# A change to a kernel

A Trainium2 kernel in raw Bass. Each change is traced through the code before it is run; then its result is given, and at the end why.

## The inputs

From the reference program:

~~~python
kernel_name = 'mk_dlrm_tower_d1_rec_r8_8f63c8'
~~~

The reference program's inputs, by name, type and shape:

~~~text
r_dense_features: float32 [2048, 128]
ids: int32 [2048, 26]
tbl_0: float32 [1250, 128]
tbl_1: float32 [1000, 128]
tbl_2: float32 [1250, 128]
tbl_3: float32 [12500, 128]
tbl_4: float32 [1250, 128]
tbl_5: float32 [1000, 128]
tbl_6: float32 [125000, 128]
tbl_7: float32 [1000, 128]
tbl_8: float32 [1250, 128]
tbl_9: float32 [1000, 128]
tbl_10: float32 [12500, 128]
tbl_11: float32 [1250, 128]
tbl_12: float32 [1250, 128]
tbl_13: float32 [1250, 128]
tbl_14: float32 [1250, 128]
tbl_15: float32 [1250, 128]
tbl_16: float32 [1250, 128]
tbl_17: float32 [1000, 128]
tbl_18: float32 [1250, 128]
tbl_19: float32 [1250, 128]
tbl_20: float32 [1000, 128]
tbl_21: float32 [1250, 128]
tbl_22: float32 [1000, 128]
tbl_23: float32 [12500, 128]
tbl_24: float32 [1000, 128]
tbl_25: float32 [1000, 128]
W_top1: float32 [607, 512]
b_top1: float32 [512]
W_top2: float32 [512, 256]
b_top2: float32 [256]
W_top3: float32 [256, 1]
~~~

## The kernel

This version passes the check below. Parts that the changes do not touch are left out, as marked.

~~~python
from contextlib import ExitStack
import numpy as np
import concourse.bass as bass
from concourse import mybir
F32, F32R, I32 = mybir.dt.float32, mybir.dt.float32r, mybir.dt.int32
ALU = mybir.AluOpType
RELU, ABS = mybir.ActivationFunctionType.Relu, mybir.ActivationFunctionType.Abs
P = 128
BATCH, D, FEATURES = 2048, 128, 26
TILES = BATCH // P
PER_BLOCK = 4
BLOCKS = TILES // PER_BLOCK
LAST = BLOCKS - 1
COLS = PER_BLOCK * P
PER_HALF = 2
HALF_COLS = PER_HALF * P
VECTORS = FEATURES + 1
REACH = (VECTORS - 1) // 2
# ... lines 19 to 42 stand in the diff
SQUARE = AT_ONCE * VECTORS
HALF_P = P // AT_ONCE
SPAN = P // IN_QUAD
LOADED = VECTORS + SPAN
PER_BANK = 8
FILLS = QUADS // PER_BANK
WRAPPED = VECTORS + REACH
F_PER_K = P // REACH
K_PAIRS = F_PER_K * REACH
K_TILES = 1 + PAIRS // K_PAIRS
PAIR_SLICES = K_TILES - 1
# ... lines 54 to 79 stand in the diff
    place, n = (chunks_before(s) + part[0]) % HOT_PLACES, len(part)
    first = min(n, HOT_PLACES - place)
    return [run for run in ((part[0], first, place), (part[0] + first, n - first, 0)) if run[1]]
def by_act(half):
    s, h = divmod(half, 2)
    return h == 1 and s in ACT_HOTS
def hots_by_act(half):
    return sum(by_act(i) for i in range(half + 1))
def hots_by_dve(half):
    return half + 1 - hots_by_act(half)
def free_places(half):
    if HALF_ENDS[half] <= HOT_PLACES:
        return 0
    last_read = HALF_ENDS[half] - 1 - HOT_PLACES
    return 1 + next(i for i, end in enumerate(HALF_ENDS) if last_read < end)
def look_steps(half):
    s, h = divmod(half, 2)
    part = list(halves(s)[h])
    return [("look", s, part[:2]), ("look", s, part[2:])]
# ... lines 99 to 101 left out
def matmuls(step):
    return 2 * len(step[2]) if step[0] == "look" else 2
def merge(looks, outs, spread):
    at = [(spread * (i + 0.5) / len(looks), 0, i) for i in range(len(looks))]
    at += [((i + 0.5) / len(outs), 1, i) for i in range(len(outs))]
    return [(looks, outs)[which][i] for _, which, i in sorted(at)]
def work_after(t):
    m, u = divmod(t, PER_BLOCK)
    if m == LAST:
# ... lines 111 to 124 stand in the diff
    if t == TILES - 2:
# ... lines 126 to 139 stand in the diff
        elif step[0] == "product" and step[3] == (K_TILES if step[2] in FIRST else LAYER1) - 1:
            ends.append(("out", step[1], step[2]))
    return ends
ENDS = [done_in(steps) for steps in STEPS]
def looks_in(t):
    return [end[1] for end in ENDS[t] if end[0] == "look"]
def moves_by(t):
# ... lines 147 to 154 stand in the diff
    return cut
def out_number(v, i):
    return v * OUTS + i
def part_of(t):
    h = next(h for h, (first, tiles) in enumerate(STORED) if first <= t < first + tiles)
    return h, t - STORED[h][0]
def unit_parts(v):
    return [h for h, (first, _) in enumerate(STORED) if unit_of(first)[0] == v]
def unit_of(t):
    m, u = divmod(t, PER_BLOCK)
    v = next(v for v, (of, a, b) in enumerate(UNITS) if of == m and a <= u * P < b)
# ... lines 166 to 168 left out
def pair_rows():
    at = {}
    for a in range(VECTORS):
        for b in range(a + 1, VECTORS):
            at[a, b] = D + len(at)
    rows = []
    for f in range(VECTORS):
        for k in range(1, REACH + 1):
            pair = SLOT_VECTORS[f], SLOT_VECTORS[(f + k) % VECTORS]
            rows.append(at[min(pair), max(pair)])
    return rows
def build(nc, dense, ids, ids_by_feature, tables, W1, b1, W2, b2, W3, y):
    with ExitStack() as ctx:
        def sb(name, shape, dt=F32):
            return ctx.enter_context(nc.sbuf_tensor(name, shape, dt))
        def sem(name):
# ... lines 185 to 196 stand in the diff
            low_table.append(sb(f"low_table{i}", shape, F32R))
            high_table.append(sb(f"high_table{i}", shape, F32R))
        table_parts = [high_table, low_table]
        one_hot = sb("one_hot", [P, HOT_PLACES, COLS], F32R)
        chunk_row = {c: sb(f"chunk_row{c}", [P, c]) for c in sorted(set(CHUNKS))}
        identity = sb("identity", [P, P])
        ones = sb("ones", [P, 1])
        first_use = sb("first_use", [P, 1])
        looked_up = sb("looked_up", [P, LOOK_PLACES, COLS])
        all_combined = sb("all_combined", [P, P * VECTORS + LOADED - SQUARE])
        combined = all_combined[:, 0:P * VECTORS].rearrange("d (p v) -> d p v", v=VECTORS)
        all_dots = sb("all_dots", [P, SQUARE * PER_HALF * QUADS])
        with nc.sbuf_tensor("dense_cols", [P, 2, COLS], F32) as dense_cols:
            pass
        low_dense = sb("low_dense", [P, 2, COLS], F32R)
        high_dense = sb("high_dense", [P, COLS], F32R)
        with nc.sbuf_tensor("pairs", [P, PAIR_SLICES, COLS], F32) as pairs:
            pass
        low_pairs = sb("low_pairs", [P, PAIR_SLICES, COLS], F32R)
        high_pairs = sb("high_pairs", [P, PAIR_SLICES, COLS], F32R)
        with nc.sbuf_tensor("w1_again", [P, H1], F32) as w1_again:
            pass
        hidden1 = sb("hidden1", [P, LAYER1, COLS])
        hidden2 = sb("hidden2", [P, LAYER2, PER_BLOCK, P])
        with nc.sbuf_tensor("w1", [P, K_TILES, H1], F32) as w1:
            pass
        low_w1 = sb("low_w1", [P, K_TILES, H1], F32R)
        high_w1 = sb("high_w1", [P, K_TILES, H1], F32R)
        w1_parts = [high_w1, low_w1]
        pairs_parts = [high_pairs, low_pairs]
        w2 = sb("w2", [P, LAYER1, H2])
        w3 = sb("w3", [P, LAYER2])
        bias1 = sb("bias1", [P, LAYER1])
        bias2 = sb("bias2", [P, LAYER2])
        y_sb = sb("y_sb", [P, TILES])
        block_scratch = [nc.dram_tensor(f"block_scratch{i}", (P, WRAPPED, PER_HALF * QUADS), F32).ap() for i in range(2)]
        last_scratch = [nc.dram_tensor(f"last_scratch{i}", (P, WRAPPED, STORED[2 * LAST + i][1] * QUADS), F32).ap()
                        for i in range(len(STORED) - 2 * LAST)]
        short_bank = [bank(f"short_bank{i}") for i in range(SHORT_BANKS)]
        look_bank = [bank(f"look_bank{i}") for i in range(LOOK_BANKS)]
        out_bank = [bank(f"out_bank{i}") for i in range(OUT_BANKS)]
        ids_loaded = sem("ids_loaded")
        spread_loaded = [sem(f"spread_loaded{i}") for i in range(ID_PLACES)]
        table_loaded = [sem(f"table_loaded{i}") for i in range(TABLE_PLACES)]
        table_high = sem("table_high")
        table_split = sem("table_split")
        weights_loaded = sem("weights_loaded")
        weights_folded = sem("weights_folded")
        weights_high = sem("weights_high")
        weights_split = sem("weights_split")
        weights_whole = sem("weights_whole")
        inputs_high = sem("inputs_high")
# ... lines 249 to 255 stand in the diff
        act_hot_ready = sem("act_hot_ready")
        ones_ready = sem("ones_ready")
        half_done = sem("half_done")
        look_copied = sem("look_copied")
        look_moved = sem("look_moved")
        turned_done = sem("turned_done")
        even_copied = sem("even_copied")
        odd_copied = sem("odd_copied")
        dense_copied = sem("dense_copied")
        dots_done = sem("dots_done")
        dots_copied = sem("dots_copied")
        out_done = sem("out_done")
        out_copied = sem("out_copied")
        late_copied = sem("late_copied")
        scratch_stored = [sem(f"scratch_stored{i}") for i in range(5)]
        pairs_loaded = [sem(f"pairs_loaded{i}") for i in range(4)]
        y_stored = sem("y_stored")
# ... lines 273 to 285 stand in the diff
            return scratch_stored[2 + h - 2 * LAST], STORES * 16
        def loaded(v):
            return pairs_loaded[max(0, v - LAST + 1)], PAIR_LOADS * len(unit_parts(v)) * 16 * (v + 1 if v < LAST else 1)
        def copied(n):
            return (out_copied, n + 1) if n < LAST * OUTS else (late_copied, n + 1 - LAST * OUTS)
        def dots_of(h):
            first, tiles = STORED[h]
            at = first % PER_HALF * SQUARE * QUADS
            return all_dots[:, at:at + SQUARE * tiles * QUADS].rearrange("p (c q) -> p c q", c=SQUARE)
# ... lines 295 to 299 left out
        def scratch_of(h):
            return block_scratch[h % 2] if h < 2 * LAST else last_scratch[h - 2 * LAST]
        def store_dots(h, j):
            to, of = scratch_of(h)[j * SPAN:(j + 1) * SPAN], dots_of(h)
            row, c = j // AT_ONCE * HALF_P + j % AT_ONCE * VECTORS, j % AT_ONCE * VECTORS
            return [(to[:, 1:VECTORS, :], of[row:row + SPAN, c + 1:c + VECTORS, :]),
                    (to[:, VECTORS:WRAPPED, :], of[row:row + SPAN, c:c + REACH, :])]
        def load_pairs(v, h, k, j):
            first, tiles = STORED[h]
            u = first - UNITS[v][0] * PER_BLOCK - UNITS[v][1] // P
            to = pairs[0:K_PAIRS, k, UNITS[v][1]:UNITS[v][2]].rearrange("p (j q) -> p j q", j=IN_QUAD)
            step = WRAPPED + 1
            at = step * F_PER_K * k + 1
            of = scratch_of(h)[j * SPAN:(j + 1) * SPAN].rearrange("f g q -> (f g) q")[at:at + step * F_PER_K]
            of = of.rearrange("(f k) q -> f k q", k=step)[:, 0:REACH]
            return to[:, j, u * QUADS:(u + tiles) * QUADS], of
        def bias_and_place(v, i):
            m, a, b = UNITS[v]
            of = out_bank[out_number(v, i) % OUT_BANKS]
# ... lines 319 to 324 left out
        def result_and_place(v):
            m, a, b = UNITS[v]
            return (y_sb[:, m * PER_BLOCK + a // P:m * PER_BLOCK + b // P],
                    out_bank[out_number(v, THIRD) % OUT_BANKS][:, a // P:b // P])
        @block.sync
        def _(sp):
            def load_dense(m):
                if m > 1:
                    sp.wait_ge(out_done, out_number(m - 2, LAYER1))
# ... lines 334 to 348 stand in the diff
                    if by_act(2 * s + 1):
                        sp.wait_ge(act_hot_ready, hots_by_act(2 * s + 1))
                    load_ids(s + ID_PLACES)
                if s + TABLE_PLACES < LOOKS:
                    sp.wait_ge(half_done, 2 * (s + 1))
                    load_table(s + TABLE_PLACES)
            def load_weights():
                sp.dma_start(w1[:, 0, :], W1[0:D, :]).then_inc(weights_loaded, 16)
                sp.dma_start(w1_again[:], W1[D + PAIRS:D + PAIRS + D, :]).then_inc(weights_loaded, 16)
                sp.dma_start(w1[0:K_PAIRS, 1:K_TILES, :],
                             W1[D:D + PAIRS, :].rearrange("(k p) n -> p k n", p=K_PAIRS)).then_inc(weights_loaded, 16)
                sp.dma_start(w2[:], W2.rearrange("(k p) n -> p k n", p=P)).then_inc(weights_loaded, 16)
                with nc.allow_non_contiguous_dma(reason="a few hundred words of biases, once"):
                    sp.dma_start(w3[:], W3.rearrange("(k p) o -> p (k o)", p=P)).then_inc(weights_loaded, 16)
                    sp.dma_start(bias1[:], b1.rearrange("(k p) -> p k", p=P)).then_inc(weights_loaded, 16)
                    sp.dma_start(bias2[:], b2.rearrange("(k p) -> p k", p=P)).then_inc(weights_loaded, 16)
            def store_part(h, samples):
                sp.wait_ge(dots_copied, sum(STORED[h]) * FILLS)
                if h > 1 and h % 2 == 0 and h < 2 * LAST:
                    sp.wait_ge(*loaded(h // 2 - 1))
                for j in samples:
                    for to, of in store_dots(h, j):
                        sp.dma_start(to, of).then_inc(part_stored(h)[0], 16)
            def load_part(h, samples):
                v = unit_of(STORED[h][0])[0]
                sp.wait_ge(*part_stored(h))
                if v > 0:
                    sp.wait_ge(out_done, out_number(UNITS[v][0] - 1, LAYER1))
                for j in samples:
                    for k in range(PAIR_SLICES):
                        to, of = load_pairs(v, h, k, j)
                        sp.dma_start(to, of).then_inc(loaded(v)[0], 16)
            sp.dma_start(all_ids[:], ids_by_tile).then_inc(ids_loaded, 16)
            for s in range(ID_PLACES):
                load_ids(s)
                load_table(s)
            for s in range(ID_PLACES, TABLE_PLACES):
# ... lines 386 to 392 stand in the diff
                looks = looks_in(t)
                last = t == TILES - 1
                ends = [h for h, part in enumerate(STORED) if t + 1 == sum(part)]
                for h in ends:
                    store_part(h, range(IN_QUAD // 2) if last else range(IN_QUAD))
                for h in ends:
                    if h % 2 == 1 or h >= 2 * LAST:
                        load_part(h, range(IN_QUAD // 2) if last else range(IN_QUAD))
                for s in looks:
                    load_ahead(s)
                if u == PER_BLOCK - 2 and m < LAST:
# ... lines 404 to 406 left out
                if u == PER_BLOCK - 2 and m > 0 and m + 1 < BLOCKS:
                    load_dense(m + 1)
            sp.wait_ge(*copied(LAST * OUTS - 1))
            sp.wait_ge(*copied(len(UNITS) * OUTS - 1))
            sp.dma_start(y.rearrange("(p t) o -> p (t o)", t=TILES), y_sb[:]).then_inc(y_stored, 16)
            sp.wait_ge(y_stored, 16)
# ... lines 413 to 423 stand in the diff
            for c in chunk_row:
                nc.gpsimd.iota(chunk_row[c][:], pattern=[[1, c]], base=0, channel_multiplier=c,
                               allow_small_or_imprecise_dtypes=True).then_inc(constants_ready, 1)
            pool.wait_ge(identity_cleared, 1)
            nc.gpsimd.affine_select(out=identity[:], in_=identity[:], compare_op=ALU.not_equal, fill=1.0, base=0,
                                    pattern=[[-1, P]], channel_multiplier=1).then_inc(constants_ready, 1)
            pool.wait_ge(ids_loaded, 16)
# ... lines 431 to 442 stand in the diff
                    pe.wait_ge(table_split, s + 1)
                h = int(chunks[0] >= c_all // 2)
                if by_act(2 * s + h):
                    pe.wait_ge(act_hot_ready, hots_by_act(2 * s + h))
                else:
                    pe.wait_ge(one_hot_ready, hots_by_dve(2 * s + h))
                for c in chunks:
                    for part in (HIGH, LOW):
                        last = nc.tensor.matmul(look_bank[s % LOOK_BANKS][:], table_parts[part][s % TABLE_PLACES][0:ROWS_K, c, :],
                                                one_hot[0:ROWS_K, (chunks_before(s) + c) % HOT_PLACES, :],
                                                start=(c == 0 and part == HIGH), stop=(c == c_all - 1 and part == LOW))
                if chunks[-1] in (c_all // 2 - 1, c_all - 1):
                    last.then_inc(half_done, 1)
            def out_use(v, i):
                return out_bank[out_number(v, i) % OUT_BANKS]
            def wait_for_bank(v, i):
                if out_number(v, i) >= OUT_BANKS:
                    pe.wait_ge(*copied(out_number(v, i) - OUT_BANKS))
            def product(v, i, k):
# ... lines 462 to 465 left out
                if i in FIRST:
                    rows_k, last_k = (P if k == 0 else K_PAIRS), K_TILES - 1
                    if m < LAST:
# ... lines 469 to 473 left out
                        for weight, of in PART_PAIRS:
                            last = nc.tensor.matmul(out, w1_parts[weight][0:rows_k, k, i * P:(i + 1) * P], of_parts[of],
                                                    start=(k == 0 and weight == of), stop=(k == last_k and weight == LOW))
                    else:
# ... lines 478 to 483 left out
                        last = nc.tensor.matmul(out, w1[0:rows_k, k, i * P:(i + 1) * P], of, start=(k == 0), stop=(k == last_k))
                else:
                    o, last_k = i - LAYER1, LAYER1 - 1
                    pe.wait_ge(*copied(out_number(v, k)))
                    last = nc.tensor.matmul(out, w2[:, k, o * P:(o + 1) * P], hidden1[:, k, a:b], start=(k == 0),
                                            stop=(k == last_k))
                if k == last_k:
                    last.then_inc(out_done, 1)
            def third(v):
                m, a, b = UNITS[v]
                wait_for_bank(v, THIRD)
                pe.wait_ge(*copied(out_number(v, THIRD) - 1))
                for u in range(a // P, b // P):
                    for k in range(LAYER2):
                        last = nc.tensor.matmul(out_use(v, THIRD)[:, u:u + 1], hidden2[:, k, u, :], w3[:, k:k + 1],
# ... lines 499 to 516 stand in the diff
                    for q in range(PER_BANK):
                        for j in range(0, IN_QUAD, AT_ONCE):
                            at = ((b * PER_BANK + q) * IN_QUAD + j) * VECTORS
                            row = j // AT_ONCE * HALF_P
                            last = nc.tensor.matmul(fill_bank(b)[row:row + LOADED, q * SQUARE:(q + 1) * SQUARE],
                                                    all_combined[:, at:at + LOADED], all_combined[:, at:at + SQUARE],
                                                    start=True, stop=True)
                    last.then_inc(dots_done, 1)
            def work(steps):
                for kind, *of in steps:
                    if kind == "look":
                        look_up(*of)
                    elif kind == "product":
                        product(*of)
                    elif kind == "third":
# ... lines 532 to 534 left out
            work(START)
            for t in range(TILES):
                dot_tile(t)
                work(STEPS[t])
        @block.scalar
        def _(act):
# ... lines 541 to 547 stand in the diff
                nc.scalar.copy(high_table[i][0:ROWS_K, 0:c, :], whole_table[i][0:ROWS_K, 0:c, :]).then_inc(table_high, 1)
            def make_half(half):
                s, h = divmod(half, 2)
                act.wait_ge(spread_loaded[s % ID_PLACES], (s // ID_PLACES + 1) * 16)
# ... lines 552 to 558 stand in the diff
                act.wait_ge(act_distances, hots_by_act(half))
                for c, n, place in runs_of(s, h):
                    hots = one_hot[:, place:place + n, :]
                    last = nc.scalar.activation(hots, hots, RELU, bias=ones[:, 0:1], scale=-1.0)
# ... lines 563 to 584 stand in the diff
                m, u = divmod(t, PER_BLOCK)
                v, place = unit_of(t)
                _, a, b = UNITS[v]
                act.wait_ge(dense_loaded[m % 2], (m // 2 + 1) * 16)
                wait_for_tile(t)
                nc.scalar.copy(
                    combined[:, :, 0].rearrange("d (i j) -> d j i", j=IN_QUAD),
# ... lines 592 to 598 stand in the diff
            def copy_dots(t, b):
                h, place = part_of(t)
                if h > 0 and place == 0 and b == 0:
                    act.wait_ge(*part_stored(min(h - 1, 2 * LAST)))
                act.wait_ge(dots_done, t * FILLS + b + 1)
                at = place * QUADS + b * PER_BANK
                nc.scalar.copy(dots_of(h)[:, :, at:at + PER_BANK],
                               fill_bank(b)[:, 0:PER_BANK * SQUARE].rearrange("p (q c) -> p c q", q=PER_BANK)).then_inc(
                                   dots_copied, 1)
            def copy_out(v, i):
                if (v, i) == (0, 0):
                    act.wait_ge(weights_loaded, WEIGHT_LOADS * 16)
                act.wait_ge(out_done, out_number(v, i) + 1)
                if i == THIRD:
                    to, of = result_and_place(v)
                    nc.scalar.copy(to, of).then_inc(out_copied, 1)
# ... lines 615 to 617 left out
            def high_weights():
                act.wait_ge(weights_folded, 1)
                for to, of in zip(weight_parts(high_w1), weight_parts(w1)):
                    last = nc.scalar.copy(to, of)
                last.then_inc(weights_high, 1)
            def high_inputs(m):
                act.wait_ge(*loaded(m))
                for whole, high, _ in input_views(m):
                    last = nc.scalar.copy(high, whole)
                last.then_inc(inputs_high, 1)
            def copy_ends(ends):
                for kind, *of in ends:
                    if kind == "turn":
                        t, g = of
# ... lines 632 to 648 stand in the diff
                    elif of[0] < LAST:
                        copy_out(*of)
            act.wait_ge(ones_ready, 1)
            nc.scalar.activation(first_use[:], ones[:], ABS)
            high_part(0)
            act.wait_ge(constants_ready, 2 + len(chunk_row))
            high_part(1)
            make_half(2 * ACT_HOTS[0] + 1)
            start = done_in(START)
            copy_ends(start[:LOOKS_BEFORE_TURN])
            copy_dense(0)
            copy_ends(start[LOOKS_BEFORE_TURN:])
            for t in range(TILES):
                for b in range(FILLS):
                    copy_dots(t, b)
                if t + 1 < TILES:
# ... lines 665 to 669 left out
            act.wait_ge(dots_copied, TILES * FILLS)
# ... lines 671 to 674 left out
            act.wait_ge(out_done, out_number(LAST - 1, LAYER1))
            for j in range(IN_QUAD // 2, IN_QUAD):
                for k in range(PAIR_SLICES):
                    to, of = load_pairs(v, h, k, j)
                    nc.scalar.dma_start(to, of).then_inc(loaded(v)[0], 16)
# ... lines 680 to 706 stand in the diff
                nc.vector.tensor_copy(to, of).then_inc(even_copied, 1)
            def copy_out(v, i):
                dve.wait_ge(out_done, out_number(v, i) + 1)
# ... lines 710 to 718 left out
            def low_weights():
                dve.wait_ge(weights_high, 1)
                for to, of, high in zip(weight_parts(low_w1), weight_parts(w1), weight_parts(high_w1)):
                    last = nc.vector.tensor_tensor(to, of, high, ALU.subtract)
                last.then_inc(weights_split, 1)
            def whole_weights():
                dve.wait_ge(out_done, out_number(LAST - 1, LAYER1))
                for to, low, high in zip(weight_parts(w1), weight_parts(low_w1), weight_parts(high_w1)):
                    last = nc.vector.tensor_tensor(to, high, low, ALU.add)
                last.then_inc(weights_whole, 1)
            def low_inputs(m):
                dve.wait_ge(inputs_high, m + 1)
# ... lines 731 to 761 stand in the diff
                if t == TILES - 3:
                    whole_weights()
                for kind, *of in ENDS[t]:
                    if kind == "out" and of[0] >= LAST:
                        copy_out(*of)
_INS = (['r_dense_features', 'ids'] + [f'tbl_{i}' for i in range(FEATURES)]
        + ['W_top1', 'b_top1', 'W_top2', 'b_top2', 'W_top3'])
def kernel(**inputs):
# ... lines 770 to 772 left out
    order = list(range(D)) + pair_rows() + list(range(D + PAIRS, D + PAIRS + D))
    arrays, args = {}, {}
    for name in _INS:
        a = np.asarray(inputs[name])
# ... lines 777 to 783 stand in the diff
            for m, first, last in UNITS:
                t = a[:, :, m * PER_BLOCK + first // P:m * PER_BLOCK + last // P, :]
                columns.append(t.transpose(3, 1, 2, 0).reshape(D, last - first))
            a = np.concatenate(columns, axis=1)
# ... lines 788 to 795 stand in the diff
    build(nc, args['r_dense_features'], args['ids'], by_feature, [args[f'tbl_{i}'] for i in range(FEATURES)],
          args['W_top1'], args['b_top1'], args['W_top2'], args['b_top2'], args['W_top3'], y)
    return run(nc, [arrays], core_ids=[0]).results[0]["out_y"]
~~~

## The check

Each version is built for the chip and then run in the instruction-level simulator with its race detector on. The run must end, and the outputs must be finite and agree with the reference within bounds. A version can fail by a data race, a semaphore race, a deadlock, NaN or inf, wrong values, a read of memory that it has not written, or a refusal by the build. The simulator fills memory that was never written with NaN and refuses most reads of bytes that still belong to an earlier tile.

## Change 1, to the kernel above

~~~diff
--- before.py
+++ after.py
@@ -19,24 +19,27 @@
 PAIRS = VECTORS * REACH
 H1, H2 = 512, 256
 LAYER1, LAYER2 = H1 // P, H2 // P
-LOOKED_UP = {1: 1000, 5: 1000, 7: 1000, 9: 1000, 17: 1000, 0: 1250, 20: 1000, 22: 1000, 24: 1000, 25: 1000}
-LOOK_FEATURES = list(LOOKED_UP)
-ROW_FEATURES = [f for f in range(FEATURES) if f not in LOOKED_UP]
-N_ROW, N_LOOK = len(ROW_FEATURES), len(LOOK_FEATURES)
-LOOKS = BLOCKS * N_LOOK
-SLOT_VECTORS = [0] + [f + 1 for f in ROW_FEATURES] + [f + 1 for f in LOOK_FEATURES]
-LOOK_SLOT = 1 + N_ROW
+TABLE_ROWS = [1250, 1000, 1250, 12500, 1250, 1000, 125000, 1000, 1250, 1000, 12500, 1250, 1250, 1250, 1250, 1250, 1250,
+              1000, 1250, 1250, 1000, 1250, 1000, 12500, 1000, 1000]
+SLOT_FEATURES = [6, 3, 10, 23, 2, 4, 8, 11, 12, 13, 14, 15, 16, 18, 19, 21, 0, 1, 5, 7, 9, 17, 20, 22, 24, 25]
+SLOT_VECTORS = [0] + [f + 1 for f in SLOT_FEATURES]
+GATHERED = [16, 16, 16, 16]
+MOST_GATHERED = max(GATHERED)
+IN_BLOCK = [FEATURES - n for n in GATHERED]
+BLOCK_OF = [m for m in range(BLOCKS) for _ in range(IN_BLOCK[m])]
+LOOKS = len(BLOCK_OF)
+FIRST_LOOK = [sum(IN_BLOCK[:m]) for m in range(BLOCKS + 1)]
+LOOK_FEATURE = [SLOT_FEATURES[GATHERED[m] + s - FIRST_LOOK[m]] for s, m in enumerate(BLOCK_OF)]
 ROWS_K = 125
 ROWS_SPRAY = ROWS_K - ROWS_K % 16
-CHUNKS = [LOOKED_UP[f] // ROWS_K for f in LOOK_FEATURES]
+CHUNKS = [TABLE_ROWS[f] // ROWS_K for f in LOOK_FEATURE]
 TABLE_PLACES = 4
 HOT_PLACES = 20
 ID_PLACES = 3
 LOOK_PLACES = 15
 SPLIT_AHEAD = 2
 HIGH, LOW = range(2)
-IN_GROUP = 4
-N_GROUPS = N_ROW // IN_GROUP
+GROUPS = [[4, 4, 4, 3, 1] for _ in range(BLOCKS)]
 IN_QUAD = 4
 QUADS = P // IN_QUAD
 AT_ONCE = 2
@@ -54,26 +57,40 @@
 STORES = 2 * IN_QUAD
 PAIR_LOADS = PAIR_SLICES * IN_QUAD
 WEIGHT_LOADS = 7
-SHORT_BANKS, LOOK_BANKS, OUT_BANKS = N_GROUPS, 2, 2
+SHORT_BANKS, LOOK_BANKS, OUT_BANKS = 4, 2, 2
+ROW_BANK, ROW_COLS = 3, {8: 480, 10: 496}
 UNITS = [(m, 0, COLS) for m in range(LAST)] + [(LAST, 0, HALF_COLS), (LAST, HALF_COLS, HALF_COLS + P),
                                                (LAST, HALF_COLS + P, COLS)]
 STORED = [(t, PER_HALF) for t in range(0, TILES - PER_HALF, PER_HALF)] + [(TILES - 2, 1), (TILES - 1, 1)]
 OUTS = LAYER1 + LAYER2 + 1
 FIRST, SECOND, THIRD = range(LAYER1), range(LAYER1, LAYER1 + LAYER2), LAYER1 + LAYER2
-HALVES_AFTER = [6, 5, 5, 4]
+HALVES_AFTER = [[6, 5, 5, 4] for _ in range(LAST)]
 OUTS_AFTER = [4, 6, 7, 7]
-FIRST_MOVES = [(0, 8), (8, N_LOOK)]
+FIRST_MOVES = [8, 8, 8, 8]
 PART_PAIRS = [(HIGH, HIGH), (HIGH, LOW), (LOW, HIGH)]
 SPLIT_WEIGHTS = 2
 SPLIT_BESIDE = 2
 ACT_HOTS = [1, 2, 4, 5, 7, 8]
-BESIDE_DOTS = 2
 LOOKS_BEFORE_TURN = 4
+def group_slots(t, g):
+    sizes = GROUPS[t // PER_BLOCK]
+    first = sum(sizes[:g])
+    return range(first, first + sizes[g])
+def n_groups(t):
+    return len(GROUPS[t // PER_BLOCK])
+def groups_by(t):
+    return sum(n_groups(i) for i in range(t + 1))
+def evens_by(t):
+    return sum((n_groups(i) + 1) // 2 for i in range(t + 1))
+def odds_by(t):
+    return sum(n_groups(i) // 2 for i in range(t + 1))
+def gathered_by(t, g):
+    return sum(len(group_slots(i, g)) for i in range(t % 2, t + 1, 2) if g < n_groups(i))
 def halves(s):
-    c = CHUNKS[s % N_LOOK]
+    c = CHUNKS[s]
     return [range(c // 2), range(c // 2, c)]
 def chunks_before(s):
-    return s // N_LOOK * sum(CHUNKS) + sum(CHUNKS[:s % N_LOOK])
+    return sum(CHUNKS[:s])
 HALF_ENDS = [chunks_before(s) + part[-1] + 1 for s in range(LOOKS) for part in halves(s)]
 def runs_of(s, h):
     part = halves(s)[h]
@@ -111,14 +128,14 @@
         half, one, two = out_steps(LAST), out_steps(LAST + 1), out_steps(LAST + 2)
         return [out_steps(LAST - 1)[:12], out_steps(LAST - 1)[12:-1], [],
                 half[4:-1] + one[:2] + half[-1:] + one[2:-1] + two[:2] + one[-1:] + two[2:]][u]
-    first = (m + 1) * 2 * N_LOOK + sum(HALVES_AFTER[:u])
-    looks = [step for half in range(first, first + HALVES_AFTER[u]) for step in look_steps(half)]
+    first = 2 * FIRST_LOOK[m + 1] + sum(HALVES_AFTER[m][:u])
+    looks = [step for half in range(first, first + HALVES_AFTER[m][u]) for step in look_steps(half)]
     outs = out_steps(m - 1)[sum(OUTS_AFTER[:u]):sum(OUTS_AFTER[:u + 1])] if m > 0 else []
     if u == 0:
         return looks[:2 * SPLIT_BESIDE] + merge(looks[2 * SPLIT_BESIDE:], outs, 1.0)
     return merge(looks, outs, 0.8 if u == PER_BLOCK - 1 else 1.0)
 def steps_after(t):
-    ahead = [("turn", t + 1, g) for g in range(N_GROUPS) if t + 1 < TILES]
+    ahead = [("turn", t + 1, g) for g in range(n_groups(t + 1))] if t + 1 < TILES else []
     m, u = divmod(t, PER_BLOCK)
     if m > 1 and u == 0:
         ahead = out_steps(m - 2)[-1:] + ahead
@@ -126,14 +143,14 @@
         ahead = ahead[:-1] + out_steps(LAST - 1)[-1:] + out_steps(LAST)[:4] + ahead[-1:]
     return ahead + work_after(t)
 STEPS = [steps_after(t) for t in range(TILES)]
-START = [step for half in range(2 * N_LOOK) for step in look_steps(half)]
-START[4 * LOOKS_BEFORE_TURN:4 * LOOKS_BEFORE_TURN] = [("turn", 0, g) for g in range(N_GROUPS)]
+START = [step for half in range(2 * IN_BLOCK[0]) for step in look_steps(half)]
+START[4 * LOOKS_BEFORE_TURN:4 * LOOKS_BEFORE_TURN] = [("turn", 0, g) for g in range(n_groups(0))]
 def done_in(steps):
     ends = []
     for step in steps:
         if step[0] == "turn":
             ends.append(step)
-        elif step[0] == "look" and step[2][-1] == CHUNKS[step[1] % N_LOOK] - 1:
+        elif step[0] == "look" and step[2][-1] == CHUNKS[step[1]] - 1:
             ends.append(("look", step[1]))
         elif step[0] == "third":
             ends.append(("out", step[1], THIRD))
@@ -147,8 +164,8 @@
     return sum(len(move_parts(tile)) for tile in range(t + 1))
 def move_parts(t):
     m, u = divmod(t, PER_BLOCK)
-    wrap = -m * N_LOOK % LOOK_PLACES
-    parts = FIRST_MOVES if u == 0 else [(0, N_LOOK)]
+    wrap = -FIRST_LOOK[m] % LOOK_PLACES
+    parts = [(0, FIRST_MOVES[m]), (FIRST_MOVES[m], IN_BLOCK[m])] if u == 0 else [(0, IN_BLOCK[m])]
     cut = []
     for a, b in parts:
         cut += [(a, wrap), (wrap, b)] if a < wrap < b else [(a, b)]
@@ -185,12 +202,12 @@
             return ctx.enter_context(nc.semaphore(name))
         def bank(name):
             return ctx.enter_context(nc.psum_tensor(name, [P, 512], F32))
-        all_ids = sb("all_ids", [P, TILES, N_ROW], I32)
+        all_ids = sb("all_ids", [P, TILES, MOST_GATHERED], I32)
         spread_ids = sb("spread_ids", [P, ID_PLACES, COLS], I32)
-        rows = sb("rows", [P, 2, N_ROW, D])
+        rows = sb("rows", [P, 2, MOST_GATHERED, D])
         whole_table, low_table, high_table = [], [], []
         for i in range(TABLE_PLACES):
-            shape = [P, max(CHUNKS[s % N_LOOK] for s in range(i, LOOKS, TABLE_PLACES)), D]
+            shape = [P, max(CHUNKS[s] for s in range(i, LOOKS, TABLE_PLACES)), D]
             with nc.sbuf_tensor(f"whole_table{i}", shape, F32) as whole:
                 pass
             whole_table.append(whole)
@@ -249,7 +266,8 @@
         inputs_split = sem("inputs_split")
         identity_cleared = sem("identity_cleared")
         constants_ready = sem("constants_ready")
-        gathered = [[sem(f"gathered{i}_{g}") for g in range(N_GROUPS)] for i in range(2)]
+        row_bank_ready = sem("row_bank_ready")
+        gathered = [[sem(f"gathered{i}_{g}") for g in range(max(len(of) for of in GROUPS))] for i in range(2)]
         dense_loaded = [sem(f"dense_loaded{i}") for i in range(2)]
         one_hot_ready = sem("one_hot_ready")
         act_distances = sem("act_distances")
@@ -273,13 +291,17 @@
         block = ctx.enter_context(nc.Block())
         ids_by_tile = ids.rearrange("(p t) f -> p t f", t=TILES)
         def fill_bank(b):
-            return short_bank[N_GROUPS - FILLS + b]
+            return short_bank[b]
+        def turn_bank(g):
+            return short_bank[g % SHORT_BANKS]
+        def bank_row(c):
+            return short_bank[ROW_BANK][:, ROW_COLS[c]:ROW_COLS[c] + c]
         def group_views(t, g):
-            slot = 1 + g * IN_GROUP
-            return (combined[:, :, slot:slot + IN_GROUP],
-                    short_bank[g][:].rearrange("d (s p) -> d p s", s=IN_GROUP))
+            slots = group_slots(t, g)
+            return (combined[:, :, 1 + slots[0]:2 + slots[-1]],
+                    turn_bank(g)[:, 0:len(slots) * P].rearrange("d (s p) -> d p s", s=len(slots)))
         def landed(t, g):
-            return gathered[t % 2][g], (t // 2 + 1) * 16 * IN_GROUP
+            return gathered[t % 2][g], 16 * gathered_by(t, g)
         def part_stored(h):
             if h < 2 * LAST:
                 return scratch_stored[h % 2], STORES * 16 * (h // 2 + 1)
@@ -334,15 +356,14 @@
                     sp.wait_ge(dense_copied, (m - 1) * PER_BLOCK)
                 sp.dma_start(dense_cols[:, m % 2, :], dense[:, m * COLS:(m + 1) * COLS]).then_inc(dense_loaded[m % 2], 16)
             def load_ids(s):
-                m, n = divmod(s, N_LOOK)
                 i = s % ID_PLACES
-                sp.dma_start(spread_ids[:, i, :], ids_by_feature[m:m + 1, n, :].to_broadcast([P, COLS])).then_inc(
+                sp.dma_start(spread_ids[:, i, :], ids_by_feature[s:s + 1, :].to_broadcast([P, COLS])).then_inc(
                     spread_loaded[i], 16)
             def load_table(s):
-                n, i = s % N_LOOK, s % TABLE_PLACES
-                t = tables[LOOK_FEATURES[n]].rearrange("(p c) d -> p c d", c=CHUNKS[n])
+                i = s % TABLE_PLACES
+                t = tables[LOOK_FEATURE[s]].rearrange("(p c) d -> p c d", c=CHUNKS[s])
                 for a, b in ((0, ROWS_SPRAY), (ROWS_SPRAY, ROWS_K)):
-                    sp.dma_start(whole_table[i][a:b, 0:CHUNKS[n], :], t[a:b]).then_inc(table_loaded[i], 16)
+                    sp.dma_start(whole_table[i][a:b, 0:CHUNKS[s], :], t[a:b]).then_inc(table_loaded[i], 16)
             def load_ahead(s):
                 if s + ID_PLACES < LOOKS:
                     sp.wait_ge(one_hot_ready, hots_by_dve(2 * s + 1))
@@ -386,7 +407,7 @@
                 load_table(s)
             load_dense(0)
             load_dense(1)
-            for s in range(N_LOOK):
+            for s in range(IN_BLOCK[0]):
                 load_ahead(s)
             for t in range(TILES):
                 m, u = divmod(t, PER_BLOCK)
@@ -413,11 +434,11 @@
         @block.gpsimd
         def _(pool):
             def gather(t):
-                for slot in range(N_ROW):
-                    nc.gpsimd.indirect_dma_start(
-                        rows[:, t % 2, slot, :], None, tables[ROW_FEATURES[slot]][:, :],
-                        bass.IndirectOffsetOnAxis(ap=all_ids[:, t, slot:slot + 1], axis=0)).then_inc(
-                            gathered[t % 2][slot // IN_GROUP], 16)
+                for g in range(n_groups(t)):
+                    for slot in group_slots(t, g):
+                        nc.gpsimd.indirect_dma_start(
+                            rows[:, t % 2, slot, :], None, tables[SLOT_FEATURES[slot]][:, :],
+                            bass.IndirectOffsetOnAxis(ap=all_ids[:, t, slot:slot + 1], axis=0)).then_inc(gathered[t % 2][g], 16)
             nc.gpsimd.memset(ones[:], 1.0).then_inc(ones_ready, 1)
             nc.gpsimd.memset(identity[:], 0.0).then_inc(identity_cleared, 1)
             nc.gpsimd.memset(all_combined[:, P * VECTORS:], 0.0).then_inc(constants_ready, 1)
@@ -431,12 +452,12 @@
             gather(0)
             gather(1)
             for t in range(TILES - 2):
-                pool.wait_ge(turned_done, (t + 1) * N_GROUPS)
+                pool.wait_ge(turned_done, groups_by(t))
                 gather(t + 2)
         @block.tensor
         def _(pe):
             def look_up(s, chunks):
-                c_all = CHUNKS[s % N_LOOK]
+                c_all = CHUNKS[s]
                 if chunks[0] == 0:
                     if s >= LOOK_BANKS:
                         pe.wait_ge(look_copied, s - LOOK_BANKS + 1)
@@ -499,18 +520,19 @@
                                                 start=(k == 0), stop=(k == LAYER2 - 1))
                 last.then_inc(out_done, 1)
             def turn_group(t, g):
-                if t > 0 and g >= N_GROUPS - FILLS:
-                    pe.wait_ge(dots_copied, t * FILLS - N_GROUPS + g + 1)
+                if t > 0 and g < FILLS:
+                    pe.wait_ge(dots_copied, (t - 1) * FILLS + g + 1)
+                if g == SHORT_BANKS:
+                    pe.wait_ge(even_copied, evens_by(t - 1) + 1)
                 if t == 0 and g == 0:
                     pe.wait_ge(constants_ready, 2 + len(chunk_row))
                 pe.wait_ge(*landed(t, g))
-                for q in range(IN_GROUP):
-                    last = nc.tensor.transpose(short_bank[g][:, q * P:(q + 1) * P], rows[:, t % 2, g * IN_GROUP + q, :],
-                                               identity[:])
+                for q, slot in enumerate(group_slots(t, g)):
+                    last = nc.tensor.transpose(turn_bank(g)[:, q * P:(q + 1) * P], rows[:, t % 2, slot, :], identity[:])
                 last.then_inc(turned_done, 1)
             def dot_tile(t):
-                pe.wait_ge(even_copied, (t + 1) * N_GROUPS // 2)
-                pe.wait_ge(odd_copied, (t + 1) * N_GROUPS // 2)
+                pe.wait_ge(even_copied, evens_by(t))
+                pe.wait_ge(odd_copied, odds_by(t))
                 pe.wait_ge(dense_copied, t + 1)
                 pe.wait_ge(look_moved, moves_by(t))
                 for b in range(FILLS):
@@ -541,7 +563,7 @@
             def high_part(s):
                 if s >= LOOKS:
                     return
-                i, c = s % TABLE_PLACES, CHUNKS[s % N_LOOK]
+                i, c = s % TABLE_PLACES, CHUNKS[s]
                 if s >= TABLE_PLACES:
                     act.wait_ge(half_done, 2 * (s - TABLE_PLACES + 1))
                 act.wait_ge(table_loaded[i], (s // TABLE_PLACES + 1) * 32)
@@ -552,7 +574,7 @@
                 if free_places(half):
                     act.wait_ge(half_done, free_places(half))
                 for c in halves(s)[h]:
-                    row = chunk_row[CHUNKS[s % N_LOOK]][:, c:c + 1]
+                    row = chunk_row[CHUNKS[s]][:, c:c + 1]
                     last = nc.scalar.activation(one_hot[:, (chunks_before(s) + c) % HOT_PLACES, :],
                                                 spread_ids[:, s % ID_PLACES, :], ABS, bias=row, scale=-1.0)
                 last.then_inc(act_distances, 1)
@@ -563,22 +585,22 @@
                 last.then_inc(act_hot_ready, 1)
             def copy_look(s):
                 if s >= LOOK_PLACES:
-                    act.wait_ge(look_moved, moves_by((s - LOOK_PLACES) // N_LOOK * PER_BLOCK + PER_BLOCK - 1))
+                    act.wait_ge(look_moved, moves_by(BLOCK_OF[s - LOOK_PLACES] * PER_BLOCK + PER_BLOCK - 1))
                 act.wait_ge(half_done, 2 * (s + 1))
                 nc.scalar.copy(looked_up[:, s % LOOK_PLACES, :], look_bank[s % LOOK_BANKS][:]).then_inc(look_copied, 1)
             def wait_for_tile(t):
                 if t > 0:
                     act.wait_ge(dots_done, t * FILLS)
-            def move_looks(t, of_part):
+            def move_looks(t, first, last):
                 m, u = divmod(t, PER_BLOCK)
                 for a, b in move_parts(t):
-                    if u == 0 and not of_part[0] <= a < of_part[1]:
+                    if u == 0 and not first <= a < last:
                         continue
-                    s = m * N_LOOK + a
-                    act.wait_ge(look_copied, m * N_LOOK + b)
+                    s = FIRST_LOOK[m] + a
+                    act.wait_ge(look_copied, FIRST_LOOK[m] + b)
                     wait_for_tile(t)
                     place = s % LOOK_PLACES
-                    nc.scalar.copy(combined[:, :, LOOK_SLOT + a:LOOK_SLOT + b],
+                    nc.scalar.copy(combined[:, :, 1 + GATHERED[m] + a:1 + GATHERED[m] + b],
                                    looked_up[:, place:place + b - a, u * P:(u + 1) * P].rearrange("d n p -> d p n")).then_inc(
                                        look_moved, 1)
             def copy_dense(t):
@@ -592,7 +614,7 @@
                     dense_cols[:, m % 2, a:b].rearrange("d (j u i) -> d u j i", j=IN_QUAD, u=unit_tiles(v))[:, place]).then_inc(
                         dense_copied, 1)
             def copy_group(t, g):
-                act.wait_ge(turned_done, t * N_GROUPS + g + 1)
+                act.wait_ge(turned_done, groups_by(t - 1) + g + 1)
                 wait_for_tile(t)
                 to, of = group_views(t, g)
                 nc.scalar.copy(to, of).then_inc(odd_copied, 1)
@@ -632,17 +654,17 @@
                         if g == 0 and t > PER_BLOCK and t % PER_BLOCK == 1:
                             high_inputs(t // PER_BLOCK - 1)
                         if g == 0 and t > 0:
-                            move_looks(t, FIRST_MOVES[0])
+                            move_looks(t, 0, FIRST_MOVES[t // PER_BLOCK])
                         if g % 2 == 1:
                             copy_group(t, g)
                     elif kind == "look":
                         s, = of
                         copy_look(s)
-                        m, n = divmod(s, N_LOOK)
-                        if m == 0 and n == FIRST_MOVES[0][1] - 1:
-                            move_looks(0, FIRST_MOVES[0])
-                        if n == N_LOOK - 1:
-                            move_looks(m * PER_BLOCK, FIRST_MOVES[1])
+                        m = BLOCK_OF[s]
+                        if s == FIRST_MOVES[0] - 1:
+                            move_looks(0, 0, FIRST_MOVES[0])
+                        if s == FIRST_LOOK[m + 1] - 1:
+                            move_looks(m * PER_BLOCK, FIRST_MOVES[m], IN_BLOCK[m])
                         high_part(s + SPLIT_AHEAD)
                         if s + SPLIT_AHEAD in ACT_HOTS[1:]:
                             make_half(2 * (s + SPLIT_AHEAD) + 1)
@@ -680,27 +702,25 @@
         @block.vector
         def _(dve):
             def split_table(s):
-                i, c = s % TABLE_PLACES, CHUNKS[s % N_LOOK]
+                i, c = s % TABLE_PLACES, CHUNKS[s]
                 dve.wait_ge(table_high, s + 1)
                 nc.vector.tensor_tensor(low_table[i][0:ROWS_K, 0:c, :], whole_table[i][0:ROWS_K, 0:c, :],
                                         high_table[i][0:ROWS_K, 0:c, :], ALU.subtract).then_inc(table_split, 1)
-            def make_half(half, whole):
+            def make_half(half):
                 s, h = divmod(half, 2)
-                c_all = CHUNKS[s % N_LOOK]
                 if h == 0:
                     dve.wait_ge(spread_loaded[s % ID_PLACES], (s // ID_PLACES + 1) * 16)
                 if free_places(half):
                     dve.wait_ge(half_done, free_places(half))
-                runs = runs_of(s, h) if whole else [(c, 1, (chunks_before(s) + c) % HOT_PLACES) for c in halves(s)[h]]
-                for c, n, place in runs:
+                for c, n, place in runs_of(s, h):
                     last = nc.vector.tensor_tensor(
                         one_hot[:, place:place + n, :], spread_ids[:, s % ID_PLACES:s % ID_PLACES + 1, :].to_broadcast([P, n, COLS]),
-                        chunk_row[c_all][:, c:c + n].unsqueeze(2).to_broadcast([P, n, COLS]), ALU.is_equal)
+                        bank_row(CHUNKS[s])[:, c:c + n].unsqueeze(2).to_broadcast([P, n, COLS]), ALU.is_equal)
                 last.then_inc(one_hot_ready, 1)
                 if h == 1 or by_act(half + 1):
                     split_table(s)
             def copy_group(t, g):
-                dve.wait_ge(turned_done, t * N_GROUPS + g + 1)
+                dve.wait_ge(turned_done, groups_by(t - 1) + g + 1)
                 if t > 0:
                     dve.wait_ge(dots_done, t * FILLS)
                 to, of = group_views(t, g)
@@ -731,31 +751,32 @@
                 for whole, high, low in input_views(m):
                     last = nc.vector.tensor_tensor(low, whole, high, ALU.subtract)
                 last.then_inc(inputs_split, 1)
-            def make(made, count, whole=False):
+            def make(made, count):
                 for half in range(made, min(made + count, 2 * LOOKS)):
                     if not by_act(half):
-                        make_half(half, whole)
+                        make_half(half)
                 return min(made + count, 2 * LOOKS)
             dve.wait_ge(constants_ready, 2 + len(chunk_row))
+            for c, row in chunk_row.items():
+                nc.vector.tensor_copy(bank_row(c), row[:]).then_inc(row_bank_ready, 1)
+            dve.wait_ge(row_bank_ready, len(chunk_row))
             made = make(0, 2 * LOOKS_BEFORE_TURN + 2)
-            for g in range(0, N_GROUPS, 2):
+            for g in range(0, n_groups(0), 2):
                 copy_group(0, g)
-            made = make(made, 2 * N_LOOK - made + 4)
+            made = make(made, 2 * IN_BLOCK[0] - made + 4)
             for t in range(LAST * PER_BLOCK):
-                for g in range(0, N_GROUPS, 2):
+                for g in range(0, n_groups(t + 1), 2):
                     copy_group(t + 1, g)
                 if t > 0 and t % PER_BLOCK == 0:
                     low_inputs(t // PER_BLOCK - 1)
-                made = make(made, HALVES_AFTER[t % PER_BLOCK] - BESIDE_DOTS)
-                dve.wait_ge(dots_done, (t + 1) * FILLS + 1)
-                made = make(made, BESIDE_DOTS, whole=True)
+                made = make(made, HALVES_AFTER[t // PER_BLOCK][t % PER_BLOCK])
                 if t == SPLIT_WEIGHTS - 1:
                     fold_weights()
                 if t == SPLIT_WEIGHTS:
                     low_weights()
             for t in range(LAST * PER_BLOCK, TILES):
                 if t + 1 < TILES:
-                    for g in range(0, N_GROUPS, 2):
+                    for g in range(0, n_groups(t + 1), 2):
                         copy_group(t + 1, g)
                 if t == LAST * PER_BLOCK:
                     low_inputs(LAST - 1)
@@ -777,7 +798,7 @@
         if name == 'W_top1':
             a = a[np.array(order)]
         if name == 'ids':
-            a = a[:, ROW_FEATURES]
+            a = a[:, SLOT_FEATURES[:MOST_GATHERED]]
         if name == 'r_dense_features':
             a = a.reshape(QUADS, IN_QUAD, TILES, D)
             columns = []
@@ -788,8 +809,8 @@
         a = np.ascontiguousarray(a)
         arrays["in_" + name] = a
         args[name] = nc.dram_tensor("in_" + name, a.shape, mybir.dt.from_np(a.dtype), kind="ExternalInput").ap()
-    a = np.asarray(inputs['ids'])[:, LOOK_FEATURES].reshape(P, BLOCKS, PER_BLOCK, N_LOOK)
-    a = np.ascontiguousarray(a.transpose(1, 3, 2, 0).reshape(BLOCKS, N_LOOK, COLS))
+    a = np.asarray(inputs['ids']).reshape(P, BLOCKS, PER_BLOCK, FEATURES).transpose(1, 3, 2, 0)
+    a = np.ascontiguousarray(a[BLOCK_OF, LOOK_FEATURE].reshape(LOOKS, COLS))
     arrays["in_ids_by_feature"] = a
     by_feature = nc.dram_tensor("in_ids_by_feature", a.shape, mybir.dt.from_np(a.dtype), kind="ExternalInput").ap()
     y = nc.dram_tensor("out_y", (BATCH, 1), F32, kind="ExternalOutput").ap()
~~~

### Trace

1. Hunks in order.
 - Constants: feature order, `GATHERED`, `CHUNKS` now listed per look, `GROUPS` of 4,4,4,3,1 instead of four groups of 4.
 - `ROW_BANK, ROW_COLS`: columns 480..487 and 496..505 of `short_bank[3]`.
 - Helpers `groups_by`, `evens_by`, `odds_by`, `gathered_by`. Steps and move parts are re-expressed through `FIRST_LOOK` and `IN_BLOCK`.
 - SBUF shapes for ids, rows and tables; semaphore `row_bank_ready`; a fifth `gathered` per parity.
 - Views: `fill_bank`, `turn_bank`, `bank_row`.
 - SP id and table loads; Pool gather; PE `turn_group` and `dot_tile` waits; ACT waits and moves.
 - DVE: `make_half` reads `bank_row`, two copies fill it, and the mid-tile `dots_done` wait goes.
 - Host: ids reordered.

2. Do features, slots and rows agree? `SLOT_FEATURES` has 16 gathered entries, then 0,1,5,7,9,17,20,22,24,25. `TABLE_ROWS` gives 1250 for feature 0 and 1000 for the other nine, so each block has chunks 10,8,8,... and sums to 82. `pair_rows` uses `SLOT_VECTORS`, built from the same list. The host gathers `a[:, SLOT_FEATURES[:16]]`. `a[BLOCK_OF, LOOK_FEATURE]` on shape (4,26,4,128) gives (40,4,128), reshaped to (40,512), and `ids_by_feature[s:s+1, :]` reads row s. Values agree.

3. Table places: 10-chunk looks are s = 0,10,20,30, places 0,2,0,2; before they were 5,15,25,35, places 1,3,1,3. Two large and two small tables remain, so SBUF does not grow. `rows` keeps 16 slots.

4. Gathers: group 4 at t=0 raises `gathered[0][4]` to 16, and `landed(0,4)` waits 16*1. At t=2, group 3 waits 16*(3+3)=96. At t=15, group 0 waits 16*4*8=512. `gather(t+2)` waits `groups_by(t)`=5(t+1), so both the rows and that parity's semaphores are quiet first. Closed by `pool.wait_ge(turned_done, groups_by(t))`.

5. Turn bank reuse: group 4 goes to bank 0 behind group 0. PE waits `even_copied, evens_by(t - 1) + 1`: 1 at t=0, 4 at t=1, 46 at t=15. Group 0 is DVE's first even copy of a tile, so that count means bank 0 has been read. Dots write bank 0 after `evens_by(t)`, i.e. 3(t+1), which includes group 4. Turning group 0 of t+1 waits `dots_copied` t*4+1, so ACT has read fill 0.

6. Can that new wait deadlock? At t=0 DVE first runs `make(0, 10)`. Half 9 ends at chunk 42, and its last reader is chunk 21 in half 4, so it needs five halves; PE has done eight before the turns. `split_table(4)` needs `table_high` 5, which ACT supplies after look 2. DVE then copies group 0, needing `turned_done` 1. At t=14 PE does turns 0..3, unit products, then turn 4. The product needs whole weights, which DVE makes at t=13, before its copies of tile 15. No cycle appears in the printed lines.

7. One-hot places: after START, DVE has made its share of the first 24 halves. Half 23 ends at chunk 100, the reader is chunk 79 in half 19, so 20 halves must be done; START holds exactly 20. After t=0, half 29 ends at 124 and needs 25, while PE reaches 26. Four adjacent halves sum to at most 18, under 20, so later blocks hold. ACT's half 17 needs 13, and look 6 has already waited for 14.

8. Look moves: wraps are 0,5,10,0; the first tile of block 1 moves (0,5),(5,8),(8,10). `look_copied` waits `FIRST_LOOK[m] + b`, as the copies count. Each move is raised once. Sound.

9. New operand `bank_row`: fp32 [P,8] or [P,10] in PSUM, one PSUM input beside an SBUF input, which VectorE may take. Both copies increment `row_bank_ready`, and DVE waits 2 before the first comparison, so the bytes are written first. Do later matmuls damage them? Fills cover 8*54=432 columns; group 3 covers 384. `start=True` clears bits over the bank but not data. The constants keep their values.

10. Who else uses bank 3 meanwhile? `fill_bank(3)` and `turn_bank(3)` are both `short_bank[3]`. PE writes it with transposes and dots; ACT reads it in `copy_group(t, 3)` and `copy_dots(t, 3)`. DVE reads columns 480+ in each of its `make_half` calls. The Trainium skill's PSUM page says that two different engines on one bank and quadrant at the same time raise `PSUM_COLLISION` even at disjoint columns, reads against reads included, and that readers mostly get wrong data. All 128 partitions are read, so no quadrant is spared.

11. Does some wait order them? At the start, DVE makes halves 8 and 9 (half 9 is ACT's) before any group copy. Half 8 waits at most for `spread_loaded` and `half_done`. PE, having finished eight halves, runs `turn_group(0, 3)`, which waits `constants_ready` and `landed(0,3)` only; for t=0 even the `dots_copied` wait is skipped. Nothing makes PE wait for DVE's half 8 comparison. After group copies the case is plainer: DVE runs `make(made, 2 * IN_BLOCK[0] - made + 4)` while PE finishes the START looks and enters `dot_tile(0)`, whose fill 3 writes bank 3. DVE's halves 20..23 need at most 20 done halves and are not needed by `dot_tile(0)`, so the two are unordered. ACT's `copy_dots(0, 3)` is unordered against them too.

12. In a middle trip, t=5, DVE goes from the even copies of tile 6 straight into five halves. PE turns group 3 of tile 6 into bank 3 behind `dots_copied` 24 and its gathers. The removed `dots_done` wait would have ordered only part of this; no wait now relates a `bank_row` read to the bank's writers.

13. Weighing: addressing, counts, values and progress hold. The one fault is the bank shared by DVE reads with PE writes and ACT reads, at disjoint columns, open on every tile. Bytes do not overlap, so a detector that went purely by bytes would leave it clean; one that goes by bank reports it early, at tile 0. The forecast is a data race of the PSUM bank kind, met before any value is compared.

Verdict before the run: it fails with a data race (chance of passing: 34 in 100).

### Result

The version failed with a data race.

~~~text
PsumBankConflict: PSUM bank conflict (core 0): PE WRITE(short_bank3) and the earlier DVE READ(short_bank3) both use PSUM bank 3, partitions 0-31, and nothing orders them: the earlier instruction is DVE instruction #14 and engine PE is only synchronized with DVE instructions through #13.
Prior Instruction I-4759 : DVE TensorTensor wait:S[half_done]>=4 out=[dt.float32r@one_hot_set+7168:[[10240, 128], [1, 2048]]] in=[dt.int32@spread_ids_set+512:[[1536, 128], [0, 4], [1, 512]], dt.float32@short_bank3_set+480:[[512, 128], [1, 4], [0, 512]]] op=AluOpType.is_equal  update:S[one_hot_ready]++1
Current Instruction I-1371 :  PE Matmult wait:S[gathered0_3]>=48 out=[dt.float32@short_bank3_set:[[512, 128], [1, 128]]] in=[dt.float32@identity_set:[[128, 128], [1, 128]], dt.float32@rows_set+1536:[[4096, 128], [1, 128]]] start_tensor_calc=True stop_tensor_calc=True is_transpose=True tile_size=(128, 128) tile_position=(0, 0) 
~~~

## Why change 1 failed

Another version passed the same check. Against the failing version (the hunks that bear on the fault; one other is left out):

~~~diff
--- before.py
+++ after.py
@@ -57,8 +57,8 @@
 STORES = 2 * IN_QUAD
 PAIR_LOADS = PAIR_SLICES * IN_QUAD
 WEIGHT_LOADS = 7
-SHORT_BANKS, LOOK_BANKS, OUT_BANKS = 4, 2, 2
-ROW_BANK, ROW_COLS = 3, {8: 480, 10: 496}
+SHORT_BANKS, LOOK_BANKS, OUT_BANKS = 3, 2, 2
+ROW_COLS = {8: 0, 10: 16}
 UNITS = [(m, 0, COLS) for m in range(LAST)] + [(LAST, 0, HALF_COLS), (LAST, HALF_COLS, HALF_COLS + P),
                                                (LAST, HALF_COLS + P, COLS)]
 STORED = [(t, PER_HALF) for t in range(0, TILES - PER_HALF, PER_HALF)] + [(TILES - 2, 1), (TILES - 1, 1)]
@@ -84,6 +84,10 @@
     return sum((n_groups(i) + 1) // 2 for i in range(t + 1))
 def odds_by(t):
     return sum(n_groups(i) // 2 for i in range(t + 1))
+def turn_use(t, g):
+    return groups_by(t - 1) + t * FILLS + g
+def fill_use(t, b):
+    return groups_by(t) + t * FILLS + b
 def gathered_by(t, g):
     return sum(len(group_slots(i, g)) for i in range(t % 2, t + 1, 2) if g < n_groups(i))
 def halves(s):
@@ -250,6 +254,7 @@
         last_scratch = [nc.dram_tensor(f"last_scratch{i}", (P, WRAPPED, STORED[2 * LAST + i][1] * QUADS), F32).ap()
                         for i in range(len(STORED) - 2 * LAST)]
         short_bank = [bank(f"short_bank{i}") for i in range(SHORT_BANKS)]
+        row_bank = bank("row_bank")
         look_bank = [bank(f"look_bank{i}") for i in range(LOOK_BANKS)]
         out_bank = [bank(f"out_bank{i}") for i in range(OUT_BANKS)]
         ids_loaded = sem("ids_loaded")
@@ -290,16 +295,16 @@
         y_stored = sem("y_stored")
         block = ctx.enter_context(nc.Block())
         ids_by_tile = ids.rearrange("(p t) f -> p t f", t=TILES)
-        def fill_bank(b):
-            return short_bank[b]
-        def turn_bank(g):
-            return short_bank[g % SHORT_BANKS]
+        def fill_bank(t, b):
+            return short_bank[fill_use(t, b) % SHORT_BANKS]
+        def turn_bank(t, g):
+            return short_bank[turn_use(t, g) % SHORT_BANKS]
         def bank_row(c):
-            return short_bank[ROW_BANK][:, ROW_COLS[c]:ROW_COLS[c] + c]
+            return row_bank[:, ROW_COLS[c]:ROW_COLS[c] + c]
         def group_views(t, g):
             slots = group_slots(t, g)
             return (combined[:, :, 1 + slots[0]:2 + slots[-1]],
-                    turn_bank(g)[:, 0:len(slots) * P].rearrange("d (s p) -> d p s", s=len(slots)))
+                    turn_bank(t, g)[:, 0:len(slots) * P].rearrange("d (s p) -> d p s", s=len(slots)))
         def landed(t, g):
             return gathered[t % 2][g], 16 * gathered_by(t, g)
         def part_stored(h):
@@ -519,16 +524,24 @@
                         last = nc.tensor.matmul(out_use(v, THIRD)[:, u:u + 1], hidden2[:, k, u, :], w3[:, k:k + 1],
                                                 start=(k == 0), stop=(k == LAYER2 - 1))
                 last.then_inc(out_done, 1)
+            def wait_for_use(n):
+                before = n - SHORT_BANKS
+                if before < 0:
+                    return
+                t = next(t for t in range(TILES) if before < fill_use(t, FILLS))
+                if before >= fill_use(t, 0):
+                    pe.wait_ge(dots_copied, t * FILLS + before - fill_use(t, 0) + 1)
+                elif (before - turn_use(t, 0)) % 2 == 0:
+                    pe.wait_ge(even_copied, evens_by(t - 1) + (before - turn_use(t, 0)) // 2 + 1)
+                else:
+                    pe.wait_ge(odd_copied, odds_by(t - 1) + (before - turn_use(t, 0)) // 2 + 1)
             def turn_group(t, g):
-                if t > 0 and g < FILLS:
-                    pe.wait_ge(dots_copied, (t - 1) * FILLS + g + 1)
-                if g == SHORT_BANKS:
-                    pe.wait_ge(even_copied, evens_by(t - 1) + 1)
+                wait_for_use(turn_use(t, g))
                 if t == 0 and g == 0:
                     pe.wait_ge(constants_ready, 2 + len(chunk_row))
                 pe.wait_ge(*landed(t, g))
                 for q, slot in enumerate(group_slots(t, g)):
-                    last = nc.tensor.transpose(turn_bank(g)[:, q * P:(q + 1) * P], rows[:, t % 2, slot, :], identity[:])
+                    last = nc.tensor.transpose(turn_bank(t, g)[:, q * P:(q + 1) * P], rows[:, t % 2, slot, :], identity[:])
                 last.then_inc(turned_done, 1)
             def dot_tile(t):
                 pe.wait_ge(even_copied, evens_by(t))
@@ -536,11 +549,12 @@
                 pe.wait_ge(dense_copied, t + 1)
                 pe.wait_ge(look_moved, moves_by(t))
                 for b in range(FILLS):
+                    wait_for_use(fill_use(t, b))
                     for q in range(PER_BANK):
                         for j in range(0, IN_QUAD, AT_ONCE):
                             at = ((b * PER_BANK + q) * IN_QUAD + j) * VECTORS
                             row = j // AT_ONCE * HALF_P
-                            last = nc.tensor.matmul(fill_bank(b)[row:row + LOADED, q * SQUARE:(q + 1) * SQUARE],
+                            last = nc.tensor.matmul(fill_bank(t, b)[row:row + LOADED, q * SQUARE:(q + 1) * SQUARE],
                                                     all_combined[:, at:at + LOADED], all_combined[:, at:at + SQUARE],
                                                     start=True, stop=True)
                     last.then_inc(dots_done, 1)
@@ -625,7 +639,7 @@
                 act.wait_ge(dots_done, t * FILLS + b + 1)
                 at = place * QUADS + b * PER_BANK
                 nc.scalar.copy(dots_of(h)[:, :, at:at + PER_BANK],
-                               fill_bank(b)[:, 0:PER_BANK * SQUARE].rearrange("p (q c) -> p c q", q=PER_BANK)).then_inc(
+                               fill_bank(t, b)[:, 0:PER_BANK * SQUARE].rearrange("p (q c) -> p c q", q=PER_BANK)).then_inc(
                                    dots_copied, 1)
             def copy_out(v, i):
                 if (v, i) == (0, 0):
~~~

`bank_row(c)` returned columns of `short_bank[3]`, while `turn_bank(3)` and `fill_bank(3)` are that same bank. The columns are disjoint, but the message reports conflict by bank and partitions.

DVE first makes two copies. Then `make(0, 10)` issues halves 0, 1, 2, 4, 6, 7, 8 (3, 5, 9 are ACT's), with half 4 in two runs and a split after 1, 2, 4, 7 and 8. Split 3 is therefore #13 and half 8 is #14. Half 8 holds chunks 34..37, so places 14..17: offset 7168, and `half_done` >= 4. PE has waited only for what its first eight halves need, through #13. Its `turn_group(0, 3)` then waits `gathered0_3` >= 48 and writes the bank.

The repair cures it. `row_bank = bank("row_bank")` is read by `make_half`, filled by DVE, and used by no printed PE or ACT line. `SHORT_BANKS` falls to 3, keeping eight banks in all. The ring of `turn_use`, `fill_use` and `wait_for_use` orders reuse of those three. The original kernel was safe because `make_half` read `chunk_row` in SBUF.

The deciding rule, in the message and on the skill's PSUM page, is bank plus 32-partition quadrant. By that page a chip is harmed when the accesses overlap: `PSUM_COLLISION`, and readers mostly get wrong data (not run).

The trace in hindsight. The forecast was right. Step 11 decided it and named the very pair: DVE's half 8 against `turn_group(0, 3)`.

Step 11 says that this call "waits `constants_ready` and `landed(0,3)` only". The `constants_ready` wait stands under `g == 0`, so group 3 waits `landed(0,3)` alone.

Step 12's "no wait now relates a `bank_row` read to the bank's writers" is false. `one_hot_ready` and `table_split` order PE behind earlier halves and splits, as "synchronized with DVE instructions through #13" (split 3) shows. The pair that step 12 describes is ordered too: before the five halves of t=5, DVE's `copy_group(6, 4)` waits `turned_done` for group 4 of tile 6, which PE turns after group 3. What stays open for that turn is the last halves that DVE made at t=4, which no look has yet needed.

Step 13's "open on every tile" is false. DVE has made the last of its share of the 80 halves by t=10 (24+20+20+16, ACT's six included), and PE's looks end in the steps after tile 11, so tiles 13 to 15 are ordered.

The result settles the doubt about a detector that goes purely by bytes.

To carry over. When a constant is moved into spare columns of a PSUM bank, list every engine that uses that bank and check that a wait orders each pair, disjoint columns included.
